# A change to a kernel

A Trainium2 kernel in raw Bass. Each change is traced through the code before it is run; then its result is given, and at the end why.

## The inputs

From the reference program:

~~~python
kernel_name = 'mk_hybrid_d1_jaxref_r4_9bca28'
~~~

The reference program's inputs, by name, type and shape:

~~~text
L0_attn_a_x: float32 [8, 1024, 256]
L0_attn_a_Wq: float32 [256, 256]
L0_attn_a_Wk: float32 [64, 256]
L0_attn_a_Wv: float32 [64, 256]
L0_attn_a_Wo: float32 [256, 256]
L0_attn_a_E: float32 [255, 16]
L0_attn_b_wq: float32 [256, 256]
L0_attn_b_bq: float32 [256]
L0_attn_b_wk: float32 [256, 256]
L0_attn_b_bk: float32 [256]
L0_attn_b_wv: float32 [256, 256]
L0_attn_b_bv: float32 [256]
L0_attn_b_wo: float32 [256, 256]
L0_attn_b_bo: float32 [256]
L0_ffn_w_router: float32 [256, 32]
L0_ffn_w_gate: float32 [32, 256, 256]
L0_ffn_w_up: float32 [32, 256, 256]
L0_ffn_w_down: float32 [32, 256, 256]
~~~

## The kernel

This version passes the check below. Parts that the changes do not touch are left out, as marked.

~~~python
from contextlib import ExitStack
import concourse.bass as bass
from concourse import mybir
F32 = mybir.dt.float32
BF16 = mybir.dt.bfloat16
F32R = mybir.dt.float32r
I32 = mybir.dt.int32
U32 = mybir.dt.uint32
ALU = mybir.AluOpType
ACT = mybir.ActivationFunctionType
AX = mybir.AxisListType
P = 128
B, T, D = 8, 1024, 256
# ... lines 14 to 25 left out
KT = T // P
# ... lines 27 to 30 left out
HALF = T // 2
# ... lines 32 to 50 left out
def wait(eng, sem, count):
    if not isinstance(count, int) or count > 0:
        eng.wait_ge(sem, count)
def wait_apart(eng, s, sem, count):
    wait(eng, sem, count)
    if not isinstance(count, int):
        eng.sem_inc(s["passed"], 1)
def load_transposed(nc, kind, weights, ident):
    s, give_back = semaphores(nc, "w_read w_turned w_copied")
    with ExitStack() as ctx:
# ... lines 61 to 63 left out
        with nc.Block() as block:
# ... lines 65 to 71 left out
            def _(pe):
                pe.wait_ge(s["w_read"], 16 * len(weights))
                for n, (k, a) in enumerate(jobs):
                    rows = min(P, weights[k][0].shape[0])
                    wait(pe, s["w_copied"], n - 1)
# ... lines 77 to 101 left out
        last = nc.vector.bn_stats(stats[:, t, :], xc[:, t, :])
# ... lines 103 to 105 left out
        last = nc.vector.bn_aggr(mv[:, t, :], stats[:, t, :])
# ... lines 107 to 113 left out
        last = nc.vector.tensor_scalar(xn[:, t, :], xc[:, t, :], mv[:, t, 0:1], rstd[:, 2, t:t + 1],
                                       ALU.subtract, ALU.mult)
    last.then_inc(s["xn_ready"], 1)
def project(nc, kind, x_dram, X, w, Q, K, V, ident, clear=None, tail=None):
    A = kind == "A"
# ... lines 119 to 121 left out
    s, give_back = semaphores(nc, "w_in bias_in stat var dev rec xn_ready turned xt_ready mm v_mm q1 qf r1"
                   " v_ready bias_row bias_mm bias_col ones passed scaled combined", x_in=2, parts_out=4, v_out=2)
    with ExitStack() as ctx:
# ... lines 125 to 152 left out
        with nc.Block() as block:
# ... lines 154 to 164 left out
            def _(dve):
# ... lines 166 to 176 left out
                last.then_inc(s["bias_row"], 1)
# ... lines 178 to 181 left out
            def _(pe):
                pe.wait_ge(s["bias_row"], 1)
# ... lines 184 to 189 left out
        def chunks(eng, stages, loop=True):
            def body(i):
                for j in (0, 1):
                    for lag, step in stages:
                        k = j + lag
                        if not isinstance(i, int) or 0 <= 2 * i + k < 2 * B:
                            step(2 * i + k, k % 2, i + k // 2)
# ... lines 197 to 205 left out
        with nc.Block() as block:
            @block.sync
            def _(sp):
                def load(c, half, b):
                    wait_apart(sp, s, s["xn_ready"], c - 1)
                    sp.dma_start(xin[:, half, :, :],
                                 x_dram[b, half * HALF:(half + 1) * HALF, :]
                                 .rearrange("(t p) d -> p t d", p=P)).then_inc(s["x_in"][half], 16)
                def store(c, half, b):
# ... lines 215 to 219 left out
                    tok = slice(half * HALF, (half + 1) * HALF)
# ... lines 221 to 244 left out
            def _(dve):
# ... lines 246 to 263 left out
                def split(c, half, b):
                    dve.wait_ge(s["v_mm"], c + 1)
                    wait(dve, s["v_out"][half], 16 * 2 * b)
# ... lines 267 to 274 left out
                    for m, (prod, rows, scale, col) in enumerate(tensors):
                        dve.wait_ge(s["mm"], len(products) * c + (prod + 1))
                        wait(dve, s["r1"], M * c + (m + 1 - M))
# ... lines 278 to 282 left out
            def _(act):
# ... lines 284 to 286 left out
                def copy(c, half, b):
                    act.wait_ge(s["turned"], c + 1)
                    wait(act, s["v_mm"], c - 1)
                    nc.scalar.copy(xT[:, half, :, :], pT[:, :, :]).then_inc(s["xt_ready"], 1)
                def first_parts(c, half, b):
                    for m, (prod, rows, scale, col) in enumerate(tensors):
                        act.wait_ge(s["qf"], M * c + (m + 1))
                        wait(act, s["parts_out"][m], (2 * b + half) * (32 if A and m > 1 else 16))
                        nc.scalar.copy(parts[0:rows, m, 0, :], full[0:rows, m, :]).then_inc(s["q1"], 1)
                chunks(act, [(1, root), (0, first_parts), (1, copy)])
            @block.gpsimd
            def _(pool):
# ... lines 299 to 303 left out
                def gather(c, half, b):
                    yd, _, gidx, moved, _ = tail
                    wait(pool, s["combined"], c - 1)
# ... lines 307 to 316 left out
            def _(pe):
                def turn(c, half, b):
                    pe.wait_ge(s["xn_ready"], c + 1)
                    wait(pe, s["xt_ready"], c)
# ... lines 321 to 325 left out
                def multiply(c, half, b):
                    pe.wait_ge(s["xt_ready"], c + 1)
                    wait(pe, s["v_ready"], c)
# ... lines 329 to 333 left out
                    wait(pe, s["qf"], M * c)
# ... lines 335 to 341 left out
WIN = KT
WINDOWS = UNITS * WIN
# ... lines 344 to 350 left out
LEAD_TURN = 5
BANDS = 3
BIASES = 8
SUMS = 2 * 2 * HG * HALF // P
def windows(stages):
    for k in range(-3 * WIN - 1, WINDOWS + 2 * WIN):
        for ahead, every, step in stages:
            if 0 <= k + ahead < WINDOWS and (k + ahead) % every == 0:
                step(k + ahead)
def ring_places(A):
    found = {}
    def put(*what):
        found[what] = len(found)
    windows(([(LEAD_REL, 1, lambda g: put("r", g))] if A else [])
            + [(0, 1, lambda g: put("s", g, 0)), (0, 1, lambda g: put("s", g, 1)),
               (0, 1, lambda g: put("s", g, 2)), (0, 1, lambda g: put("s", g, 3)),
               (LEAD_TURN, WIN, lambda g: put("t", g // WIN))])
    return found
def relative_parts(nc, emb, rel, identF):
    s, give_back = semaphores(nc, "e_in e_turned e_copied e_diff e_high e_low e_placed")
    with ExitStack() as ctx:
        raw = ctx.enter_context(nc.sbuf_tensor("e_raw", [P, 2, HD], F32))
        eT = ctx.enter_context(nc.sbuf_tensor("e_T", [HD, 2 * P], F32))
        diff = ctx.enter_context(nc.sbuf_tensor("e_diff", [HD, NREL2], F32))
        parts = ctx.enter_context(nc.sbuf_tensor("e_parts", [HD, 2, NREL2], F32R))
        pt = ctx.enter_context(nc.psum_tensor("e_pt", [P, 2, P], F32))
        with nc.Block() as block:
            @block.sync
            def _(sp):
                sp.dma_start(raw[:, 0, :], emb[0:P, :]).then_inc(s["e_in"], 16)
                sp.dma_start(raw[0:NREL - P, 1, :], emb[P:NREL, :]).then_inc(s["e_in"], 16)
                sp.wait_ge(s["e_low"], 1)
                for p in range(2):
                    for at, part in enumerate((0, 1, 0)):
                        row = 64 * p + at * HD
                        sp.dma_start(rel[row:row + HD, :].bitcast(F32),
                                     parts[:, part, :].bitcast(F32)).then_inc(s["e_placed"], 16)
                sp.wait_ge(s["e_placed"], 16 * 6)
            @block.tensor
            def _(pe):
                pe.wait_ge(s["e_in"], 32)
                nc.tensor.transpose(pt[0:HD, 0, :], raw[:, 0, :], identF[:, :])
                nc.tensor.transpose(pt[0:HD, 1, 0:NREL - P], raw[0:NREL - P, 1, :],
                                    identF[0:NREL - P, 0:NREL - P]).then_inc(s["e_turned"], 1)
            @block.vector
            def _(dve):
                dve.wait_ge(s["e_turned"], 1)
                nc.vector.tensor_copy(eT[:, 0:NREL], pt[0:HD, :, :].rearrange("p a b -> p (a b)")[:, 0:NREL]).then_inc(s["e_copied"], 1)
                dve.wait_ge(s["e_copied"], 1)
                nc.vector.tensor_scalar(diff[:, :], eT[:, 1:NREL], eT[:, 0:1], None, ALU.subtract).then_inc(s["e_diff"], 1)
                dve.wait_ge(s["e_diff"], 1)
                nc.vector.tensor_copy(parts[:, 0, :], diff[:, :]).then_inc(s["e_high"], 1)
                dve.wait_ge(s["e_high"], 1)
                nc.vector.tensor_tensor(parts[:, 1, :], diff[:, :], parts[:, 0, :].bitcast(F32),
                                        ALU.subtract).then_inc(s["e_low"], 1)
    give_back()
def attend(nc, kind, Q, K, V, OV, RD, emb, RR, MD, identF, residual=None):
    A = kind == "A"
    names = "pe_full pe_free max_full max_free nm_ready ms_hi ms_ready md_out probs_used ot_copied sums_in inverted rd_out bias_row"
    rings = dict(qs_in=BODY, m_in=BODY, ks_in=3, v_in=2, od_out=2)
    if A:
        names, rings = names + " far_max tail_ready band_ready", dict(rings, rel_out=4, bias_in=BIASES)
    s, give_back = semaphores(nc, names, **rings)
    NV = 1 if A else HG
    RING, MAXRING, PARTS = (4, 3, 2) if A else (3, 4, 1)
    at_ring = ring_places(A)
    with ExitStack() as ctx:
        def sb(name, shape, dt=F32):
            return ctx.enter_context(nc.sbuf_tensor(f"{kind}a_{name}", shape, dt))
        def psum(name, shape):
            return ctx.enter_context(nc.psum_tensor(f"{kind}a_{name}", shape, F32))
        qs = sb("qs", [P, BODY, 2, HALF], F32R)
        ks = sb("ks", [P, 3, 2, T], F32R)
        vals = sb("vals", [P, 2, KT, NV, VW])
        probs = sb("probs", [P, 2, HG, HALF])
        osb = sb("osb", [P, 2, HALF])
        sums, inv = sb("sums", [P, 2, SUMS]), sb("inv", [P, 2, SUMS])
        bo = sb("bo", [P, D]) if residual else None
        nm = sb("nm", [P, 2, HG * 4])
        ms = sb("ms", [P, 2, HG * 4], F32R)
        mT = sb("mT", [2 * HG * 4, P], F32R)
        if A:
            mpart = sb("mpart", [P, 2, HG * 4, 3])
            rel = sb("rel", [P, NREL2], F32R)
            relsb = sb("relsb", [P, 4, 2, REL])
            bias = sb("bias", [P, BIASES, 2, 3 * P])
            near = sb("near", [P, BANDS, HG, 4, 3 * P])
            relative_parts(nc, emb, rel, identF)
        pE = psum("pE", [P, RING, HALF])
        pM = psum("pM", [P, MAXRING, HALF])
        pO = psum("pO", [P, HALF])
        with nc.Block() as block:
            @block.vector
            def _(dve):
                for half in (32, 96):
                    nc.vector.memset(ks[half:half + 32, :, :, :].bitcast(F32), 1.0)
                    nc.vector.memset(qs[half:half + 32, :, :, :].bitcast(F32), 0.0)
        def place(g):
            u, w = divmod(g, WIN)
            return u, w, (u // 4, (u // 2) % 2, u % 2)
        def window(block):
            return [r for r in (-1, 0, 1) if 0 <= block + r < KT]
        def of_relative(g):
            u, j = divmod(g, WIN)
            return u, 2 * (j // 4) + 1 - j % 2, 2 * ((j % 4) // 2)
        def relative_of(u, h, qb):
            return WIN * u + 4 * (h // 2) + 2 * (qb // 2) + 1 - h % 2
        def reduced(u, h, qb):
            return PARTS * (2 * (WIN * u + 4 * (h // 2) + qb) + 2 - h % 2)
        with nc.Block() as block:
            @block.sync
            def _(sp):
                def load_queries(g):
                    u, _, (body, jj, qh) = place(g)
                    if u >= BODY:
                        sp.wait_ge(s["pe_full"], at_ring["s", WIN * (u - BODY + 1) - 1, 3] + 1)
                    src = Q.rearrange("i s (d a p) t -> i p s d a t", d=HD, p=2)
                    for p in range(2):
                        for at, part in enumerate((0, 0, 1)):
                            row = 64 * p + at * HD
                            sp.dma_start(qs[row:row + HD, u % BODY, :, :].bitcast(F32),
                                         src[body, p, part, :, 2 * jj:2 * jj + 2, qh * HALF:(qh + 1) * HALF]
                                         ).then_inc(s["qs_in"][u % BODY], 16)
                def load_keys(g):
                    u, _, (body, jj, _) = place(g)
                    if u >= 6:
                        sp.wait_ge(s["pe_full"], at_ring["s", WIN * (u - 4) - 1, 3] + 1)
                    slot = (u // 2) % 3
                    for p in range(2):
                        for at, part in enumerate((0, 1, 0)):
                            row = 64 * p + at * HD
                            if A:
                                src = K.rearrange("v i s (d g) t -> i s g d v t", d=HD)[body, part, jj]
                            else:
                                src = K.rearrange("i s (d a p) t -> i s p d a t", d=HD, p=2)[
                                    body, part, p, :, 2 * jj:2 * jj + 2, :]
                            sp.dma_start(ks[row:row + HD, slot, :, :].bitcast(F32), src).then_inc(s["ks_in"][slot], 16)
                def load_values(g):
                    u, _, (body, jj, _) = place(g)
                    wait(sp, s["probs_used"], WIN * (u - 2))
                    sp.dma_start(vals[:, jj, :, :, :].rearrange("p k h c -> p (k h c)"),
                                 V[body, :, jj, :, :].rearrange("p k c -> p (k c)")).then_inc(s["v_in"][jj], 16)
                def store_relative(g):
                    sp.wait_ge(s["tail_ready"], g + 1)
                    sp.dma_start(RR[(g // WIN) % 2, 2 * (g % WIN):2 * (g % WIN) + 2, :, P + 1:P + 1 + REL]
                                 .rearrange("q p c -> p q c"), relsb[:, g % 4, :, :]).then_inc(s["rel_out"][g % 4], 16)
                def load_relative(g):
                    sp.wait_ge(s["rel_out"][g % 4], 16 * (g // 4 + 1))
                    if g >= BIASES:
                        u, h, qb = of_relative(g - BIASES)
                        sp.wait_ge(s["max_free"], reduced(u, h, qb + 1))
                    base = RR[(g // WIN) % 2, 2 * (g % WIN):2 * (g % WIN) + 2, :, :]
                    src = bass.AP(tensor=base.tensor, offset=base.offset + P - 1,
                                  ap=[[RELROW - 1, P], [P * RELROW, 2], [1, 3 * P]])
                    sp.dma_start(bias[:, g % BIASES, :, :], src).then_inc(s["bias_in"][g % BIASES], 16)
                def store_max(g):
                    u = g // WIN
                    sp.wait_ge(s["pe_free"], at_ring["t", u] + 1)
                    sp.dma_start(MD[u % BODY], mT[:, :].bitcast(F32)).then_inc(s["md_out"], 16)
                def load_max(g):
                    u = g // WIN
                    sp.wait_ge(s["md_out"], 16 * (u + 1))
                    src = MD.rearrange("b (s a p r) q -> b p s a r q", s=2, a=2, p=2)
                    for p in range(2):
                        row = 64 * p + KZ
                        sp.dma_start(qs[row:row + 2, u % BODY, :, :].bitcast(F32).rearrange("s a (r q) -> s a r q", q=P),
                                     src[u % BODY, p]).then_inc(s["m_in"][u % BODY], 16)
                def store_out(g):
                    u, _, (body, jj, qh) = place(g)
                    sp.wait_ge(s["ot_copied"], u + 1)
                    sp.dma_start(OV[body, qh, jj], osb[:, u % 2, :]).then_inc(s["od_out"][u % 2], 16)
                def load_sums(g):
                    body = g // (BODY * WIN)
                    for k in range(2):
                        sp.wait_ge(s["od_out"][k], 16 * BODY // 2 * (body + 1))
                    src = OV.rearrange("i q j (h r) t -> i r (q j h) t", h=HG)[body, HD].rearrange("n (a t) -> n a t", t=SUMS)
                    sp.dma_start(sums[:, body % 2, :], src).then_inc(s["sums_in"], 16)
                def store_inverse(g):
                    body = g // (BODY * WIN)
                    sp.wait_ge(s["inverted"], body + 1)
                    sp.dma_start(RD[body].rearrange("q h (a t) -> (q h a) t", t=SUMS),
                                 inv[:, body % 2, :]).then_inc(s["rd_out"], 16)
                if residual:
                    sp.dma_start(bo[:, :], residual[1].rearrange("(a n) -> a n", a=1)
                                 .broadcast_to([P, D])).then_inc(s["bias_row"], 16)
                windows([(24, WIN, load_queries), (20, 2 * WIN, load_keys), (14, 2 * WIN, load_values)]
                        + ([(LEAD_REL - 1, 1, store_relative), (LEAD_REL - 3, 1, load_relative)] if A else [])
                        + [(LEAD_TURN - 1, WIN, store_max), (LEAD_TURN - 2, WIN, load_max), (-WIN - 2, WIN, store_out),
                           (-BODY * WIN - 5, BODY * WIN, load_sums), (-BODY * WIN - 11, BODY * WIN, store_inverse)])
                for k in range(2):
                    sp.wait_ge(s["od_out"][k], 16 * UNITS // 2)
                sp.wait_ge(s["rd_out"], 16 * UNITS // BODY)
            @block.tensor
            def _(pe):
                def scores(n):
                    def step(g):
                        u, w, (_, _, qh) = place(g)
                        h, row = HEADS[n], 64 * (HEADS[n] % 2)
                        if w == 0 and n == 0:
                            pe.wait_ge(s["m_in"][u % BODY], 32 * (u // BODY + 1))
                        wait(pe, s["pe_free"], at_ring["s", g, n] - RING + 1)
                        out = pE[:, at_ring["s", g, n] % RING, :]
                        keys = ks[row:row + K2M, (u // 2) % 3]
                        if not A:
                            nc.tensor.matmul(out, keys[:, h // 2, w * P:(w + 1) * P], qs[row:row + K2M, u % BODY, h // 2, :],
                                             start=True, stop=True).then_inc(s["pe_full"], 1)
                            return
                        left = [b for b in range(4) if 4 * qh + b >= w + 2]
                        right = [b for b in range(4) if 4 * qh + b <= w - 2]
                        for v, blocks in ((0, left), (1, right)):
                            if blocks:
                                cols = slice(blocks[0] * P, (blocks[-1] + 1) * P)
                                last = nc.tensor.matmul(out[:, cols], keys[:, v, w * P:(w + 1) * P],
                                                        qs[row:row + K2M, u % BODY, h // 2, cols], start=True, stop=True)
                        if len(left) + len(right) == 4:
                            last.then_inc(s["pe_full"], 1)
                    return step
                def near_scores(n):
                    def step(g):
                        u, w, (_, _, qh) = place(g)
                        blocks = [b for b in range(4) if abs(w - 4 * qh - b) <= 1]
                        if w == 0 and n == 0:
                            pe.wait_ge(s["band_ready"], 2 * (u + 1))
                        for b in blocks:
                            r = w - 4 * qh - b
                            last = nc.tensor.transpose(pE[:, at_ring["s", g, n] % RING, b * P:(b + 1) * P],
                                                       near[:, u % BANDS, HEADS[n], b, (r + 1) * P:(r + 2) * P], identF[:, :])
                        if blocks:
                            last.then_inc(s["pe_full"], 1)
                    return step
                def maximum(odd, half):
                    def step(g):
                        u, w, (_, _, qh) = place(g)
                        h, qb, row = 2 * (w // 4) + odd, w % 4, 64 * odd
                        bank = 2 * reduced(u, h, qb) // PARTS - 2 + half
                        out = pM[:, bank % MAXRING, :]
                        if w == 0 and odd and half == 0:
                            pe.wait_ge(s["qs_in"][u % BODY], 96 * (u // BODY + 1))
                            if u % 2 == 0:
                                pe.wait_ge(s["ks_in"][(u // 2) % 3], 96 * (u // 6 + 1))
                        if A:
                            wait(pe, s["max_free"], bank - MAXRING + 1)
                        elif half == 0:
                            wait(pe, s["max_free"], (bank - MAXRING) // 2 + 1)
                        query = qs[row:row + KZ, u % BODY, h // 2, qb * P:(qb + 1) * P]
                        keys = ks[row:row + KZ, (u // 2) % 3]
                        if not A:
                            last = nc.tensor.matmul(out, query, keys[:, h // 2, half * HALF:(half + 1) * HALF],
                                                    start=True, stop=True)
                        else:
                            q = 4 * qh + qb
                            runs, col = [], 0
                            for v, first, n in ((1, q + 2, KT - q - 2), (0, 0, min(q + 2, KT))):
                                while n > 0:
                                    m = min(n, 4 - col % 4)
                                    runs.append((col, v, first, m))
                                    col, first, n = col + m, first + m, n - m
                            for c, v, first, m in runs:
                                if c // 4 == half:
                                    last = nc.tensor.matmul(out[:, (c % 4) * P:(c % 4 + m) * P], query,
                                                            keys[:, v, first * P:(first + m) * P], start=True, stop=True)
                        if A or half == 1:
                            last.then_inc(s["max_full"], 1)
                    return step
                def relative(g):
                    u, h, qb = of_relative(g)
                    row = 64 * (h % 2)
                    if g % WIN == 0:
                        pe.wait_ge(s["qs_in"][u % BODY], 96 * (u // BODY + 1))
                    wait(pe, s["pe_free"], at_ring["r", g] - RING + 1)
                    for k in range(2):
                        last = nc.tensor.matmul(pE[:, at_ring["r", g] % RING, k * NREL2:(k + 1) * NREL2],
                                                qs[row:row + K2, u % BODY, h // 2, (qb + k) * P:(qb + k + 1) * P],
                                                rel[row:row + K2, :], start=True, stop=True)
                    last.then_inc(s["pe_full"], 1)
                def weigh(queries, last_part):
                    def step(g):
                        u, w, (_, jj, _) = place(g)
                        if w == 0:
                            if u % 2 == 0:
                                pe.wait_ge(s["v_in"][jj], 16 * (u // 4 + 1))
                            wait(pe, s["ot_copied"], u)
                        pe.wait_ge(s["pe_free"], at_ring["s", g, 3] + 1)
                        for h in range(HG):
                            last = nc.tensor.matmul(pO[h * VW:(h + 1) * VW, queries], vals[:, jj, w, 0 if A else h, :],
                                                    probs[:, g % 2, h, queries], start=(w == 0 and queries.start == 0),
                                                    stop=(w == WIN - 1 and last_part),
                                                    tile_position=(0, h * VW))
                        if last_part:
                            last.then_inc(s["probs_used"], 1)
                    return step
                def turn_max(g):
                    u = g // WIN
                    pe.wait_ge(s["ms_ready"], u + 1)
                    wait(pe, s["pe_free"], at_ring["t", u] - RING + 1)
                    nc.tensor.matmul(pE[0:2 * HG * 4, at_ring["t", u] % RING, 0:P],
                                     ms[:, :, :].rearrange("p s r -> p (s r)").bitcast(F32),
                                     identF[:, :], start=True, stop=True).then_inc(s["pe_full"], 1)
                windows(([(LEAD_REL, 1, relative)] if A else [])
                        + [(0, 1, scores(0)), (LEAD_MAX, 1, maximum(1, 0)), (0, 1, scores(1)), (LEAD_MAX, 1, maximum(1, 1))]
                        + ([(0, 1, near_scores(0)), (0, 1, near_scores(1))] if A else [])
                        + [(-1, 1, weigh(slice(0, HALF) if A else slice(0, HALF // 2), A))]
                        + [(0, 1, scores(2)), (LEAD_MAX, 1, maximum(0, 0)), (0, 1, scores(3)), (LEAD_MAX, 1, maximum(0, 1))]
                        + ([(0, 1, near_scores(2)), (0, 1, near_scores(3))] if A else [(-1, 1, weigh(slice(HALF // 2, HALF), True))])
                        + [(LEAD_TURN, WIN, turn_max)])
            @block.vector
            def _(dve):
                def maximum(g):
                    u, w, (_, _, qh) = place(g)
                    if A and w == 0:
                        wait(dve, s["band_ready"], 2 * (u - 1))
                        if u >= BANDS:
                            dve.wait_ge(s["pe_full"], at_ring["s", WIN * (u - BANDS + 1) - 1, 3] + 1)
                    qb = w % 4
                    for odd in (1, 0):
                        h = 2 * (w // 4) + odd
                        at = h * 4 + qb
                        bank = 2 * reduced(u, h, qb) // PARTS - 2
                        first, second = (pM[:, (bank + half) % MAXRING, :] for half in range(2))
                        if not A:
                            both = pM[:, bank % MAXRING:bank % MAXRING + 2, :].rearrange("p a k -> p (a k)")
                            dve.wait_ge(s["max_full"], reduced(u, h, qb))
                            nc.vector.reduce_max(nm[:, u % 2, at:at + 1], both, AX.X, negate=True).then_inc(s["max_free"], 1)
                            continue
                        dve.wait_ge(s["max_full"], reduced(u, h, qb) - 1)
                        nc.vector.reduce_max(mpart[:, u % 2, at, 0:1], first, AX.X).then_inc(s["max_free"], 1)
                        dve.wait_ge(s["max_full"], reduced(u, h, qb))
                        blocks = window(4 * qh + qb)
                        far, lo = (KT - len(blocks)) * P - HALF, (blocks[0] + 1) * P
                        r = relative_of(u, h, qb)
                        nc.vector.reduce_max(mpart[:, u % 2, at, 1:2], second[:, 0:far], AX.X)
                        dve.wait_ge(s["bias_in"][r % BIASES], 16 * (r // BIASES + 1))
                        nc.vector.tensor_tensor_reduce(out=near[:, u % BANDS, h, qb, lo:lo + len(blocks) * P],
                                                       in0=second[:, far:HALF], in1=bias[:, r % BIASES, qb % 2, lo:lo + len(blocks) * P],
                                                       scale=1.0, scalar=-3.0e38, op0=ALU.add, op1=ALU.max,
                                                       accum_out=mpart[:, u % 2, at, 2:3]).then_inc(s["max_free"], 1)
                    if w % 4 == 3:
                        dve.wait_ge(s["max_free"], 2 * PARTS * (g + 1))
                        if A:
                            of = slice(2 * (w - 3), 2 * (w + 1))
                            nc.vector.reduce_max(nm[:, u % 2, of], mpart[:, u % 2, of, :], AX.X,
                                                 negate=True).then_inc(s["nm_ready"], 1)
                    if w == WIN - 1:
                        if A:
                            dve.wait_ge(s["nm_ready"], 2 * (u + 1))
                        if u > 0:
                            dve.wait_ge(s["pe_free"], at_ring["t", u - 1] + 1)
                        nc.vector.tensor_copy(ms[:, 0, :], nm[:, u % 2, :]).then_inc(s["ms_hi"], 1)
                        dve.wait_ge(s["ms_hi"], u + 1)
                        nc.vector.tensor_tensor(ms[:, 1, :], nm[:, u % 2, :], ms[:, 0, :].bitcast(F32),
                                                ALU.subtract).then_inc(s["ms_ready"], 1)
                def invert(g):
                    body = g // (BODY * WIN)
                    dve.wait_ge(s["sums_in"], 16 * (body + 1))
                    wait(dve, s["rd_out"], 16 * (body - 1))
                    nc.vector.reciprocal(inv[:, body % 2, :], sums[:, body % 2, :]).then_inc(s["inverted"], 1)
                windows([(LEAD_MAX, 1, maximum), (-BODY * WIN - 9, BODY * WIN, invert)])
            @block.gpsimd
            def _(pool):
                def tail(g):
                    pool.wait_ge(s["pe_free"], at_ring["r", g] + 1)
                    nc.gpsimd.tensor_copy(relsb[:, g % 4, :, NREL2:REL],
                                          relsb[:, g % 4, :, NREL2 - 1:NREL2].broadcast_to([P, 2, P])).then_inc(s["tail_ready"], 1)
                def band(g):
                    u, w, (_, _, qh) = place(g)
                    two = w // 4
                    pool.wait_ge(s["nm_ready"], 2 * u + two + 1)
                    edge, lo = (0, P) if qh == 0 else (3, 0)
                    rest = slice(1, 4) if qh == 0 else slice(0, 3)
                    for h in (2 * two, 2 * two + 1):
                        m = nm[:, u % 2, h * 4:(h + 1) * 4]
                        one = near[:, u % BANDS, h, edge, lo:lo + 2 * P]
                        nc.gpsimd.tensor_tensor(one, one, m[:, edge:edge + 1].broadcast_to([P, 2 * P]), ALU.add)
                        three = near[:, u % BANDS, h, rest, :]
                        last = nc.gpsimd.tensor_tensor(three, three, m[:, rest].unsqueeze(2).broadcast_to([P, 3, 3 * P]), ALU.add)
                    last.then_inc(s["band_ready"], 1)
                if residual:
                    pool.wait_ge(s["bias_row"], 16)
                    for t in range(0, NT, CT):
                        rows = residual[0][:, t:t + CT, :]
                        nc.gpsimd.tensor_tensor(rows, rows, bo[:, :].unsqueeze(1).broadcast_to([P, CT, D]), ALU.add)
                if A:
                    windows([(LEAD_REL, 1, tail), (LEAD_MAX - 3, 4, band)])
            @block.scalar
            def _(act):
                def exp(n):
                    def step(g):
                        act.wait_ge(s["pe_full"], at_ring["s", g, n] + 1)
                        if n == 0:
                            wait(act, s["probs_used"], g - 1)
                        nc.scalar.activation(probs[:, g % 2, HEADS[n], :], pE[:, at_ring["s", g, n] % RING, :],
                                             ACT.Exp).then_inc(s["pe_free"], 1)
                    return step
                def copy_relative(g):
                    act.wait_ge(s["pe_full"], at_ring["r", g] + 1)
                    if g >= 4:
                        act.wait_ge(s["rel_out"][g % 4], 16 * (g // 4))
                    nc.scalar.copy(relsb[:, g % 4, :, 0:NREL2], pE[:, at_ring["r", g] % RING, 0:2 * NREL2]
                                   .rearrange("p (q c) -> p q c", q=2)).then_inc(s["pe_free"], 1)
                def copy_max(g):
                    u = g // WIN
                    act.wait_ge(s["pe_full"], at_ring["t", u] + 1)
                    wait(act, s["md_out"], 16 * u)
                    nc.scalar.copy(mT[:, :], pE[0:2 * HG * 4, at_ring["t", u] % RING, 0:P]).then_inc(s["pe_free"], 1)
                def copy_out(g):
                    u = g // WIN
                    act.wait_ge(s["probs_used"], WIN * (u + 1))
# ... lines 758 to 766 stand in the diff
        for ahead, step in stages:
            if 0 <= k + ahead < 2 * B:
                step(k + ahead)
def after_attention(nc, kind, x_dram, X, OV, RD, w, identF, BUF, gate, gidx, sent, before):
    A = kind == "A"
    BN = 4
    s, give_back = semaphores(
        nc, "w_in divided wo_mm added stats aggr var dev rec shifts xn_ready moved_on turned xt_ready"
        " routed shifted mask iota set choosing ranking oh cum ranked row placed weighed",
        o_in=BN, d_in=BN, x_in=2)
    with ExitStack() as ctx:
        def sb(name, shape, dt=F32):
            return ctx.enter_context(nc.sbuf_tensor(f"{kind}o_{name}", shape, dt))
        def psum(name, shape):
            return ctx.enter_context(nc.psum_tensor(f"{kind}o_{name}", shape, F32))
        woT = sb("woT", [P, 2, D])
        wr = sb("wr", [P, 2, E])
        load_transposed(nc, f"{kind}o", [(w["o"], woT, as_is)], identF)
        osl, den = sb("osl", [P, BN, 2, CHUNK]), sb("den", [P, BN, 2, CHUNK])
        xin = sb("xin", [P, 2, CT, D]) if A else None
        stats, mv = sb("stats", [P, CT, 6]), sb("mv", [P, 2, CT, 2])
        rstd = sb("rstd", [P, 2, 5, CT])
        xn = sb("xn", [P, BN, CT, D])
        xT = sb("xT", [P, 2, CHUNK])
        LG = sb("LG", [P, NT, E])
        upper = sb("upper", [P, P], BF16)
        allone = sb("allone", [P, P], BF16)
        ei = sb("ei", [P, E])
        eint = sb("eint", [P, E], I32)
        w3, w1 = sb("w3", [P, CT, E]), sb("w1", [P, CT, E])
        weights, total = sb("weights", [P, NT, E]), sb("total", [P, 2, NT])
        onehot = sb("onehot", [P, 2, CT * E], BF16)
        carry = sb("carry", [P, E])
        choice = sb("choice", [P, 2, 2, CT])
        small = sb("small", [P, 4, CT])
        sidx = sb("sidx", [P, NT], U32)
        pW = psum("pW", [P, 2, CT, D])
        pT = psum("pT", [P, 2, CHUNK])
        pL = psum("pL", [P, CT, E])
        pC = psum("pC", [P, (CT + 1) * E])
        def tiles(c):
            return slice(c * CT, (c + 1) * CT)
        def rows_of(c):
            return xin[:, c % 2, :, :] if A else X[:, tiles(c), :]
        with nc.Block() as block:
            @block.sync
            def _(sp):
# ... lines 814 to 824 left out
                def load_x(c):
                    b, half = divmod(c, 2)
                    wait(sp, s["added"], c - 1)
                    sp.dma_start(xin[:, c % 2, :, :], x_dram[b, half * HALF:(half + 1) * HALF, :]
# ... lines 829 to 831 left out
            def _(dve):
# ... lines 833 to 844 left out
                def add(c):
# ... lines 846 to 854 left out
                    wait(dve, s["moved_on"], c - 1)
# ... lines 856 to 869 left out
                def choose(c):
# ... lines 871 to 879 left out
                    wait(dve, s["placed"], c - 1)
# ... lines 881 to 905 left out
            def _(pool):
                def place(c):
                    first, rank, row, past, last_row = choice[:, c % 2, 0, :], choice[:, c % 2, 1, :], *(
                        small[:, k, :] for k in (1, 2, 3))
                    here = slice(c * CT, (c + 1) * CT)
# ... lines 911 to 940 left out
            def _(act):
# ... lines 942 to 953 left out
                def copy_turned(c):
                    act.wait_ge(s["turned"], c + 1)
                    wait(act, s["routed"], c)
                    nc.scalar.copy(xT[:, :, :], pT[:, :, :]).then_inc(s["xt_ready"], 1)
# ... lines 958 to 967 left out
            def _(pe):
                pe.wait_ge(s["w_in"], 16)
                def project_out(c):
                    pe.wait_ge(s["divided"], c + 1)
                    wait(pe, s["added"], c - 1)
# ... lines 973 to 977 left out
                def turn(c):
                    pe.wait_ge(s["xn_ready"], c + 1)
                    wait(pe, s["xt_ready"], c)
# ... lines 981 to 985 left out
                def route(c):
                    pe.wait_ge(s["xt_ready"], c + 1)
                    wait(pe, s["shifted"], c)
# ... lines 989 to 993 left out
                def count(c):
                    pe.wait_ge(s["oh"], c + 1)
                    wait(pe, s["ranked"], c)
# ... lines 997 to 1007 left out
def experts(nc, name, w, BUF, YD, identF):
# ... lines 1009 to 1014 left out
    with ExitStack() as ctx:
# ... lines 1016 to 1027 left out
        def expert_loop(eng, stages):
            def body(i):
                for j in range(R):
                    for lag, step in stages:
                        k = j + lag
                        if not isinstance(i, int) or 0 <= R * i + k < E:
                            step(R * i + k, k % R, i + k // R)
# ... lines 1035 to 1040 left out
        with nc.Block() as block:
# ... lines 1042 to 1065 left out
            def _(pe):
                def turn(e, slot, body):
                    pe.wait_ge(s["in_x"][slot], 32 * (body + 1))
                    wait(pe, s["xt_ready"], e)
# ... lines 1070 to 1076 left out
                def gate_up(e, slot, body):
                    pe.wait_ge(s["in_w"][slot], 48 * (body + 1))
                    pe.wait_ge(s["xt_ready"], e + 1)
                    wait(pe, s["hidden"], e)
# ... lines 1081 to 1086 left out
                def down(e, slot, body):
                    pe.wait_ge(s["hidden"], e + 1)
                    wait(pe, s["y_ready"], e)
# ... lines 1090 to 1098 left out
            def _(act):
                def copy(e, slot, body):
                    act.wait_ge(s["x_turned"], e + 1)
                    wait(act, s["gu_mm"], 2 * (e - 1))
                    nc.scalar.copy(xT[:, slot % 2, :, :], pT[:, :, 0:CAP]).then_inc(s["xt_ready"], 1)
                def silu(e, slot, body):
                    act.wait_ge(s["gu_mm"], 2 * e + 1)
                    wait(act, s["hidden"], e)
                    nc.scalar.activation(sg[:, :, :], pG[:, :, 0:CAP], ACT.Silu).then_inc(s["silu"], 1)
                expert_loop(act, [(0, silu), (1, copy)])
            @block.vector
            def _(dve):
                def multiply(e, slot, body):
                    dve.wait_ge(s["silu"], e + 1)
                    dve.wait_ge(s["gu_mm"], 2 * e + 2)
                    wait(dve, s["down_mm"], e - 1)
                    nc.vector.tensor_tensor(hid[:, slot % 2, :, :], sg[:, :, :], pU[:, :, 0:CAP],
                                            ALU.mult).then_inc(s["hidden"], 1)
                def copy(e, slot, body):
                    dve.wait_ge(s["down_mm"], e + 1)
                    wait(dve, s["y_out"][slot % 2], 32 * (2 * body + slot // 2))
                    nc.vector.tensor_copy(y[:, slot % 2, 0:FULL, :], pY[:, 0:FULL, :])
                    nc.vector.tensor_copy(y[0:LASTR, slot % 2, FULL, :], pY[0:LASTR, FULL, :]).then_inc(s["y_ready"], 1)
                expert_loop(dve, [(0, multiply), (-1, copy)])
    give_back()
def combine(nc, X, YD, gate, gidx, out, moved, before):
    R = MOVES
    s, give_back = semaphores(nc, "combined", out_sent=4)
    with ExitStack() as ctx:
        yt = ctx.enter_context(nc.sbuf_tensor("final_yt", [P, R, D], F32))
        with nc.Block() as block:
            @block.gpsimd
            def _(pool):
                for t in range(NT):
                    wait(pool, s["combined"], t - R + 1)
# ... lines 1134 to 1153 left out
def block_kernel(nc, x, a_wq, a_wk, a_wv, a_wo, emb, b_wq, b_bq, b_wk, b_bk, b_wv, b_bv, b_wo, b_bo,
# ... lines 1155 to 1160 left out
    OV = nc.dram_tensor("attended", (2 * B, 2, 2, P, HALF), F32).ap()
    RD = nc.dram_tensor("reciprocals", (2 * B, 2, 2 * HG, HALF), F32).ap()
# ... lines 1163 to 1199 left out
        for kind, w, before in (("A", wa, 0), ("B", wb, 16 * (NT // (2 * MOVES)))):
# ... lines 1201 to 1228 left out
~~~

## The check

Each version is built for the chip and then run in the instruction-level simulator with its race detector on. The run must end, and the outputs must be finite and agree with the reference within bounds. A version can fail by a data race, a semaphore race, a deadlock, NaN or inf, wrong values, a read of memory that it has not written, or a refusal by the build. The simulator fills memory that was never written with NaN and refuses most reads of bytes that still belong to an earlier tile.

## Change 1, to the kernel above

~~~diff
--- before.py
+++ after.py
@@ -758,9 +758,9 @@
                     wait(act, s["od_out"][u % 2], 16 * (u // 2))
                     nc.scalar.copy(osb[:, u % 2, :], pO[:, :]).then_inc(s["ot_copied"], 1)
                 windows(([(LEAD_REL, 1, copy_relative)] if A else [])
-                        + [(0, 1, exp(0))] + ([] if A else [(-WIN - 1, WIN, copy_out)]) + [(0, 1, exp(1))]
-                        + ([(-WIN, WIN, copy_out)] if A else [])
-                        + [(0, 1, exp(2)), (0, 1, exp(3)), (LEAD_TURN, WIN, copy_max)])
+                        + [(0, 1, exp(0)), (0, 1, exp(1))]
+                        + ([(-WIN, WIN, copy_out), (0, 1, exp(2))] if A else [(0, 1, exp(2)), (-WIN, WIN, copy_out)])
+                        + [(0, 1, exp(3)), (LEAD_TURN, WIN, copy_max)])
     give_back()
 def in_steps(*stages):
     for k in range(-4, 2 * B + 4):
~~~

### Trace

1. The diff is one hunk, in the ScalarE `windows` list of `attend`.
 - First line: `exp(1)` now directly follows `exp(0)`, and B's `(-WIN - 1, WIN, copy_out)` goes away.
 - Second line: A gets `copy_out` at `-WIN` and then `exp(2)`; B gets `exp(2)` and then `copy_out` at `-WIN`.
 - Third line: `exp(3)` and `copy_max`.
 - It touches `pO`, `osb`, `probs_used`, `ot_copied`, `od_out`, and the timing of `pe_free`. No shape or index changes.

2. Kind A. The old list reads relative, exp0, exp1, copy_out(-WIN), exp2, exp3, copy_max. The new list reads the same. A is unchanged.

3. Kind B placement, WIN = 8. `step(k + ahead)` with `ahead = -8` gives u = k/8 - 1, so unit 0 is copied at k = 8, unit 1 at k = 16, and the last at k = WINDOWS. Before, these were k = 9, 17 and WINDOWS+1. All lie inside `range(..., WINDOWS + 2 * WIN)`, so each unit is still copied exactly once and in order.

4. Can ScalarE block PE? At k = 8, `copy_out` needs `probs_used` >= 8. That is the second `weigh` of g = 7, which PE issues at k = 8 after `scores(3)(8)`. Meanwhile `exp(3)(8)` stands behind `copy_out`.
 With RING = 3, let a be the place of s3 at g = 8; s0, s1 and s2 are a-3, a-2 and a-1. No "t" lies between them, since "t" is placed where (k+5) % 8 == 0, that is k = 3, 11, and after s3.
 `scores(3)(8)` waits `pe_free` >= a-2, meaning a-3 (s0) is freed. `exp(0)(8)` is ahead of `copy_out`, so that is met.

5. The other PE waits before that `weigh`: `weigh` itself asks for `pe_free` of s3 at g = 7, which ScalarE did at k = 7. `scores(0)(8)` asks for `m_in`; its `load_max` is at k = 5, after `store_max` at k = 4 and `copy_max` at k = 3. PE `maximum` waits on `max_free` from VectorE. VectorE waits on `max_full` and on "t" of the previous unit. LEAD_MAX is in left-out lines, but the wait for "t" u-1 concerns a turn one unit before the one these maxima feed, so `exp(3)(8)` is not in it. Nothing up to the second `weigh` needs `exp(3)(8)`. A middle trip, k = 16, has the same offsets: a-3 is s0 at g = 16. At k = WINDOWS no scores or exps remain, and `weigh(WINDOWS-1)` needs only the exps of k = WINDOWS-1.

6. The next PE trip: at k = 9, `scores(0)` takes place a+1 and needs s1(8) freed; `scores(1)` needs s2(8) freed. Both exps are now ahead of `copy_out`. Then `weigh` of g = 8 (w = 0) waits `ot_copied` >= 1 and s3(8). ScalarE supplies both at k = 8, `copy_out` and then `exp(3)`. No cycle is left.

7. Is `pO` read before it is complete, or rewritten underneath? `copy_out` waits `probs_used` >= WIN*(u+1), attached to the last matmul of the second query half at w = 7. The Trainium skill (tensor engine page) says matmuls start and end in program order, so the first half is finished too. The next write to `pO` waits `ot_copied` >= u+1, attached to the copy. The two engines' accesses to that bank are therefore ordered both ways.

8. `osb[:, u % 2]`: the copy waits `od_out[u % 2]` >= 16*(u//2). For u = 2 at k = 24 that is 16, from the store of unit 0 issued by SP at k = 10. SP's entries before k = 10 wait on earlier scores, values or turns, for example `load_queries` on s3 of k-1, whose `pe_full` precedes. Could two stores share one semaphore? Store u+2 needs `ot_copied` u+3, and that copy waited for store u's full 16, so at most one per parity is in flight.

9. `probs`: `exp(3)(8)` writes slot 0. PE's `weigh(7)` reads slot 1. Slot 0's previous reader, `weigh(6)`, is covered by `exp(0)(8)` waiting `probs_used` >= 7. Delaying `exp(3)` exposes no slot.

10. `pe_free` counting: `copy_out` increments `ot_copied` only. The exps and `copy_max` keep ring order, so each count still names the same place. `load_sums` at 32m+5 and `invert` at 32m+9 wait for copies that now come at 32m, earlier than before.

11. Forecast: the riskiest point is the B copy waiting on PE with `exp(3)` behind it. It closes through `wait(pe, s["pe_free"], at_ring["s", g, n] - RING + 1)`, which for s3 asks only for s0 of the same window. Nothing found fails.

Verdict before the run: it passes the check (chance of passing: 95 in 100).

### Result

The version passed the check. It also gave the right result on a Trainium2 chip.

## Why change 1 passed

A near version failed with a data race:

~~~text
PsumBankConflict: PSUM bank conflict (core 0): Activation READ(Ba_pO) and the earlier PE WRITE(Ba_pO) both use PSUM bank 7, partitions 0-31, and nothing orders them: the earlier instruction is PE instruction #12795 and engine Activation is only synchronized with PE instructions through #12790.
Prior Instruction I-42669 :  PE Matmult wait:S[pe_free]>=34 out=[dt.float32@Ba_pO_set+256:[[512, 32], [1, 256]]] in=[dt.float32@Ba_probs_set+2304:[[4096, 128], [1, 256]], dt.float32@Ba_vals_set+896:[[2048, 128], [1, 32]]] start_tensor_calc=False stop_tensor_calc=True tile_size=(128, 32) tile_position=(0, 0) 
[cut]
~~~

From that version to this one (the hunks that bear on the fault; 4 others are left out):

~~~diff
--- before.py
+++ after.py
@@ -632,13 +630,13 @@
                             if u % 2 == 0:
                                 pe.wait_ge(s["v_in"][jj], 16 * (u // 4 + 1))
-                        if w == 0 and u > 0:
-                            pe.wait_ge(s["ot_copied"], COPIES * (u - 1) + 1 + first_copy)
+                            wait(pe, s["ot_copied"], u)
                         pe.wait_ge(s["pe_free"], at_ring["s", g, 3] + 1)
                         for h in range(HG):
                             last = nc.tensor.matmul(pO[h * VW:(h + 1) * VW, queries], vals[:, jj, w, 0 if A else h, :],
                                                     probs[:, g % 2, h, queries], start=(w == 0 and queries.start == 0),
-                                                    stop=(w == WIN - 1),
+                                                    stop=(w == WIN - 1 and last_part),
                                                     tile_position=(0, h * VW))
-                        last.then_inc(s["probs_used" if last_part else "half_summed"], 1)
+                        if last_part:
+                            last.then_inc(s["probs_used"], 1)
                     return step
                 def turn_max(g):
@@ -755,15 +753,13 @@
                     wait(act, s["md_out"], 16 * u)
                     nc.scalar.copy(mT[:, :], pE[0:2 * HG * 4, at_ring["t", u] % RING, 0:P]).then_inc(s["pe_free"], 1)
-                def copy_out(queries, summed):
-                    def step(g):
-                        u = g // WIN
-                        act.wait_ge(s[summed], WIN * (u + 1))
-                        wait(act, s["od_out"][u % 2], 16 * (u // 2))
-                        nc.scalar.copy(osb[:, u % 2, queries], pO[:, queries]).then_inc(s["ot_copied"], 1)
-                    return step
+                def copy_out(g):
+                    u = g // WIN
+                    act.wait_ge(s["probs_used"], WIN * (u + 1))
+                    wait(act, s["od_out"][u % 2], 16 * (u // 2))
+                    nc.scalar.copy(osb[:, u % 2, :], pO[:, :]).then_inc(s["ot_copied"], 1)
                 windows(([(LEAD_REL, 1, copy_relative)] if A else [])
-                        + [(0, 1, exp(0))] + ([] if A else [(-WIN - 1, WIN, copy_out(slice(HALF // 2, HALF), "probs_used"))]) + [(0, 1, exp(1))]
-                        + [(-WIN, WIN, copy_out(slice(0, HALF), "probs_used") if A else copy_out(slice(0, HALF // 2), "half_summed"))]
-                        + [(0, 1, exp(2)), (0, 1, exp(3)), (LEAD_TURN, WIN, copy_max)])
+                        + [(0, 1, exp(0)), (0, 1, exp(1))]
+                        + ([(-WIN, WIN, copy_out), (0, 1, exp(2))] if A else [(0, 1, exp(2)), (-WIN, WIN, copy_out)])
+                        + [(0, 1, exp(3)), (LEAD_TURN, WIN, copy_max)])
     give_back()
 def in_steps(*stages):
~~~

Moving B's `copy_out` to `-WIN` puts it close behind the PE work it needs. Two things could break.

The first is `pO`. `copy_out` waits `act.wait_ge(s["probs_used"], WIN * (u + 1))`, and `probs_used` rises only on the last matmul of the second query half. PE finishes matmuls in order (the Trainium skill, the TensorE page), so both halves are complete. The next unit's writes wait on `ot_copied`.

The near version released its first-half copy on `half_summed`. Its message names a PE write to `Ba_pO_set+256`, 256 columns wide, with `stop_tensor_calc=True`: the second half at w = 7. ScalarE was synchronized only through #12790, and the write is #12795. The four matmuls of `scores(2)`, `maximum(0, 0)`, `scores(3)` and `maximum(0, 1)` fit between. The reader is likely the first-half copy; its columns are not printed. Disjoint columns do not help: the Trainium skill's PSUM page sets the conflict by bank and 32-partition quadrant.

The second is a cycle, since `exp(3)` stands behind a copy that waits for PE. `scores(3)` asks `pe_free` only up to `scores(0)` of the same window, because RING = 3, and `exp(0)` is ahead of the copy.

The trace in hindsight. The forecast was right. Steps 4 to 6 decided the progress question and step 7 the `pO` bank. Recounting confirms copies at k = 8, 16 and WINDOWS, with `scores(3)` needing only place a-3 freed, and the next window's first two scores needing a-2 and a-1. Step 5 says openly that LEAD_MAX is left out. Steps 8 and 10 use BODY = 4 for "s3 of k-1" and "32m+5" though its definition is also left out; `body` as `u // 4` beside `g // (BODY * WIN)` supports that value. The pass settles in the simulator that these left-out constants cause no cycle, and the separate chip run gave the right result.

To carry over. When a PSUM copy is moved earlier in an engine's order, check that its wait covers every write to that bank and quadrant, other columns included, and that the ring releases the producer needs stand ahead of the copy.
